# A change to a kernel

A Trainium2 kernel in raw Bass. Each change is traced through the code before it is run; then its result is given, and at the end why.

## The inputs

From the reference program:

~~~python
kernel_name = 'mk_macaron_d1_jaxref_r8_c119d0'
~~~

The reference program's inputs, by name, type and shape:

~~~text
L0_attn_hidden_states: float32 [4, 512, 256]
L0_attn_wq_a: float32 [256, 64]
L0_attn_q_a_norm_w: float32 [64]
L0_attn_wq_b: float32 [64, 2048]
L0_attn_wkv_a: float32 [256, 128]
L0_attn_kv_a_norm_w: float32 [64]
L0_attn_wkv_b: float32 [64, 2048]
L0_attn_wo: float32 [1024, 256]
L0_ffn_gate_kernel: float32 [256, 8]
L0_ffn_w0_kernel: float32 [8, 256, 512]
L0_ffn_w1_kernel: float32 [8, 256, 512]
L0_ffn_wo_kernel: float32 [8, 512, 256]
~~~

## The kernel

This version passes the check below. Parts that the changes do not touch are left out, as marked.

~~~python
import math
from contextlib import ExitStack, contextmanager
import numpy as np
import concourse.bass as bass
from concourse import mybir
F32 = mybir.dt.float32
I32 = mybir.dt.int32
U32 = mybir.dt.uint32
ALU = mybir.AluOpType
ACT = mybir.ActivationFunctionType
AX = mybir.AxisListType
P = 128
B, S, D = 4, 512, 256
T = B * S
NT = T // P
GT = S // P
NG = NT // GT
KC = D // P
E, TOPK, MLP = 8, 2, 512
MC = MLP // P
REGION = T + P
TILES = (T * TOPK + E * (P - 1)) // P
SPARE = TILES - T * TOPK // P
ROW = D + 2
SKIP = 1 << 20
WEXP = 2 * KC * MLP + MC * D
NH, HD, ROPE = 16, 64, 64
HALF = ROPE // 2
PAIRS = NH // 2
SCALE = (HD + ROPE) ** -0.5
VW = HD + 1
NPAIR = B * PAIRS
LN_EPS, RMS_EPS = 1e-5, 1e-6
# ... lines 34 to 46 left out
C_ID, C_UP, C_ONE = 0, P, 2 * P
C_IOTA = 3 * P
C_BASE = C_IOTA + E
C_J = C_BASE + E
C_STEP = C_J + TILES
C_HALF = C_STEP + NT
C_KCOS = C_HALF + NT
C_KSIN = C_KCOS + GT * HALF
C_COS = C_KSIN + GT * HALF
C_SIN = C_COS + S
C_ALL = C_SIN + S
def constants():
# ... lines 59 to 70 left out
    c[:, C_COS:C_SIN] = np.tile(cos.T, (4, 1))
    c[:, C_SIN:C_ALL] = np.tile(sin.T, (4, 1))
    ids = (np.arange(NT)[None, :] * P + np.arange(P)[:, None]).astype(np.int32)
    return c, ids
class Steps:
    def __init__(self, eng, sem):
        self.eng, self.sem, self.done, self.it = eng, sem, 0, 0
        self.per = 0
    @contextmanager
    def loop(self, i, times, per):
        start = self.done
        self.it, self.per = i, per
        yield
        assert self.done - start == per, (self.done - start, per)
        self.it, self.per, self.done = 0, 0, start + times * per
    def step(self, ins):
        ins.then_inc(self.sem, 1)
        self.done += 1
    def settle(self):
        self.eng.wait_ge(self.sem, self.it * self.per + self.done)
def build(nc, x_in, wq_a, qn_w, wq_b, wkv_a, kvn_w, wkv_b, wo, gate, w0, w1, wout, const, ids_in, out):
    xs = nc.dram_tensor("rows_by_expert", [E * REGION + SPARE * P, ROW], F32, kind="Internal").ap()
    xd = nc.dram_tensor("x_after_moe", [T, D], F32, kind="Internal").ap()
    atd = nc.dram_tensor("attended", [T, NH * HD], F32, kind="Internal").ap()
    ctx = ExitStack()
    with ctx:
        def sb(name, shape, dt=F32):
            return ctx.enter_context(nc.sbuf_tensor(name, shape, dt))
        def sem(name):
            return ctx.enter_context(nc.semaphore(name))
        def sems(name, n):
            return [sem(f"{name}{k}") for k in range(n)]
        bank = [ctx.enter_context(nc.psum_tensor(f"bank{k}", [P, 512], F32)) for k in range(8)]
        wall = sb("expert_weights", [P, E * WEXP])
        cst = sb("constants", [P, C_ALL])
        ids = sb("token_ids", [P, NT], I32)
        gate_sb = sb("gate_weights", [P, KC, E])
        wproj = sb("attention_in_weights", [P, KC, 3 * HD])
        norm_w = sb("latent_norm_weights", [HD, 2])
        rows = [sb(f"rows{u}", [P, GT, TOPK, ROW]) for u in range(2)]
        wpair = sb("query_weights", [HD, PAIRS, 3, P])
        wvo = sb("value_out_weights", [P, PAIRS, D])
        zrow = sb("empty_rows", [P, ROW])
        small = sb("small", [P, 1024])
        shared = sb("shared", [P, 8 * 256 + 13328])
        used = [0]
        def tiny(shape, dt=F32):
            n = int(np.prod(shape))
            v = small[:, used[0]:used[0] + n]
            used[0] += n
            assert used[0] <= 1024
            if dt != F32:
                v = v.bitcast(dt)
            names = "abcd"[:len(shape)]
            return v.rearrange(f"p ({' '.join(names)}) -> p {' '.join(names)}", **dict(zip(names, shape)))
        def area(at, shape, parts=P):
            n = int(np.prod(shape))
            v = shared[0:parts, at:at + n]
            names = "abcd"[:len(shape)]
            return v.rearrange(f"p ({' '.join(names)}) -> p {' '.join(names)}", **dict(zip(names, shape)))
        ident, upper, ones = (cst[:, c:c + P] for c in (C_ID, C_UP, C_ONE))
        iota_e = cst[:, C_IOTA:C_IOTA + E]
        region_at = cst[:, C_BASE:C_BASE + E]
        minus_half = cst[:, C_HALF:C_HALF + NT]
        kcos = cst[:, C_KCOS:C_KSIN].rearrange("p (t c) -> p t c", t=GT)
        ksin = cst[:, C_KSIN:C_COS].rearrange("p (t c) -> p t c", t=GT)
        qcos, qsin = cst[:, C_COS:C_SIN], cst[:, C_SIN:C_ALL]
        stats = tiny([GT, 6])
        mv = tiny([NT, 2])
        veps = tiny([NT])
        rstd = tiny([NT])
        logit = tiny([GT, E])
        top = tiny([GT, 8])
        topi = tiny([GT, 8], U32)
        topf = tiny([GT, TOPK])
        diff = tiny([GT])
        e2 = tiny([GT])
        den = tiny([GT])
        rden = tiny([GT])
        hot1, hot2 = tiny([GT, E]), tiny([GT, E])
        mask = tiny([GT, E])
        msum = tiny([E])
        carry = tiny([E])
        place = tiny([GT, E])
        pl1, pl2 = tiny([GT, E]), tiny([GT, E])
        slotf = tiny([TOPK, GT])
        slot = [tiny([TOPK, GT], U32) for _ in range(2)]
        cnt = tiny([E])
        over = tiny([E, NT])
        ntile = tiny([E])
        tend = tiny([E])
        zero8 = tiny([E])
        cnt_i = tiny([E], I32)
        texp = tiny([TILES])
        tfirst = tiny([TILES])
        trow = tiny([TILES])
        row_tab = tiny([TILES], I32)
        wcol_tab = tiny([TILES], I32)
        ssq = tiny([GT, 3])
        rvar = tiny([GT, 3])
        rrms = tiny([GT, 3])
        negmax = tiny([8])
        rsum = tiny([GT])
        xgroup = [area(u * GT * D, [GT, D]) for u in range(2)]
        xall = area(0, [NT, D])
        o = NT * D
        stage_q = area(o, [NH * 2 * HD], HD)
        stage_kv = area(o + 2048, [NH * 2 * HD], HD)
        stage_o = area(o + 4096, [NH, D], HD)
        qnT = area(o + 8192, [NH, HD], HD)
        knT = area(o + 9216, [NH, HD], HD)
        vT = area(o + 10240, [NH, HD], HD)
        o = 2 * GT * D
        ge_tab = area(o, [TILES, E])
        o = 2 * GT * D
        xslot = [area(o + k * ROW, [ROW]) for k in range(3)]
        o += 3 * ROW + 2
        xT = [area(o + k * D, [KC, P]) for k in range(3)]
        o += 3 * D
        gated = area(o, [MLP])
        inter = area(o + MLP, [MLP])
        interT = area(o + 2 * MLP, [MC, P])
        ysb = [area(o + 3 * MLP + k * D, [D]) for k in range(3)]
        o = 2 * GT * D
        kE = area(o, [B, S])
        kO = area(o + 2048, [B, S])
        vals = area(o + 4096, [B, GT, VW])
        o += 4096 + B * GT * VW
        cqT = area(o, [B, S])
        o += 2048
        m = o
        xnT = area(m, [KC, S])
        proj = area(m + 1024, [GT, 3 * HD])
        psq = area(m + 1792, [GT, 3 * HD])
        keys = area(m + 2560, [GT, 3 * HD])
        cqn = area(m + 3328, [GT, HD])
        rt = [area(m + 3584 + k * GT * HALF, [GT, HALF]) for k in range(4)]
        qs = [[area(m + (2 * par + hh) * S, [S]) for hh in range(2)] for par in range(2)]
        prob = [area(m + 2048 + k * S, [S]) for k in range(2)]
        probT = [area(m + 3072 + k * S, [S]) for k in range(2)]
        ropeA, ropeB = area(m + 4096, [S]), area(m + 4608, [S])
        att = [area(m + 5120 + k * S, [GT, P]) for k in range(2)]
        wcur = wproj[:, :, :].rearrange("p c n -> p (c n)").rearrange("p (a n) -> p a n", a=3)
        o = 2 * GT * D
        xTr = [wvo[:, 0:KC * S // D, :].rearrange("p a n -> p (a n)").rearrange("p (c n) -> p c n", c=KC),
               area(o, [KC, S])]
        attl = [area(o + 1024 + k * 1024, [8, P]) for k in range(2)]
        attT = [area(o + 3072 + k * 1024, [8, P]) for k in range(2)]
        const_in, x_in_sem = sem("const_in"), sems("x_group_in", NG)
        attw_in, moew_in, xd_copied, spare_zeroed = sem("attw_in"), sem("moew_in"), sem("xd_copied"), sem("spare_zeroed")
        zrow_ready = sem("zrow_ready")
        own_v, own_a, own_p = sem("own_v"), sem("own_a"), sem("own_p")
        veps_ready, rstd_ready = sems("veps_ready", 3), sems("rstd_ready", 3)
        xn_ready, xn_psum = sems("xn_ready", 3), sems("xn_psum", 3)
        xn_sb0, xn_sb1 = sems("xn_sb_a", 3), sems("xn_sb_b", 3)
        xn_copied = sems("xn_copied", 2)
        logits_psum, diff_ready, e2_ready = sems("logits_psum", 2), sems("diff_ready", 2), sems("e2_ready", 2)
        mask_ready, ranks_psum = sems("mask_ready", 2), sems("ranks_psum", 2)
        slots_ready = sems("slots_ready", 2)
        scattered = [sems(f"scattered{f}_", 2) for f in range(2)]
        carry_ready, counts_psum, tables_ready, tails_zeroed = sems("carry_ready", 2), sems("counts_psum", 2), sems("tables_ready", 2), sems("tails_zeroed", 2)
        slots_in = [sems(f"slots_in{f}_", 3) for f in range(2)]
        xt_psum, xt_sb = sems("xt_psum", 2), sems("xt_sb", 2)
        h0_psum, h1_psum = sems("h0_psum", 2), sems("h1_psum", 2)
        silu_ready, inter_ready = sems("silu_ready", 2), sems("inter_ready", 2)
        it_psum, it_sb = sems("it_psum", 2), sems("it_sb", 2)
        y_psum, y_sb = sems("y_psum", 2), sems("y_sb", 2)
        add_due = sems("add_due", 2)
        added = [sems(f"added{f}_", 3) for f in range(2)]
        scaled_w, wt_psum, wt_sb, zw_psum, vo_psum = sem("scaled_w"), sem("wt_psum"), sem("wt_sb"), sem("zw_psum"), sem("vo_psum")
        folded_w, wa_ready = sem("folded_w"), sem("wa_ready")
        xattn_in = sems("xattn_in", 2)
        proj_psum, proj_sb, var2_ready, rms_ready = sem("proj_psum"), sem("proj_sb"), sem("var2_ready"), sem("rms_ready")
        keys_ready, kT_psum, kE_sb, kO_sb = sem("keys_ready"), sem("kT_psum"), sem("kE_sb"), sem("kO_sb")
        wcur_ready, qa_psum, qb_psum, qz_psum = sem("wcur_ready"), sem("qa_psum"), sem("qb_psum"), sem("qz_psum")
        ropeA_sb, ropeB_sb, qz_sb, q_rope = sem("ropeA_sb"), sem("ropeB_sb"), sem("qz_sb"), sem("q_rope")
        s_psum, max_ready, exp_ready = sem("s_psum"), sem("max_ready"), sem("exp_ready")
        pT_psum, pT_even, pT_odd = sem("pT_psum"), sem("pT_even"), sem("pT_odd")
        o_psum, att_ready, att_stored = sem("o_psum"), sem("att_ready"), sems("att_stored", 2)
        x2in, attl_in = sems("x2in", 2), sems("attl_in", 2)
        aT_psum, aT_sb0, aT_sb1 = sem("aT_psum"), sem("aT_sb_a"), sem("aT_sb_b")
        wo_psum, x2_ready, out_stored = sem("wo_psum"), sem("x2_ready"), sems("out_stored", 2)
        block = ctx.enter_context(nc.Block())
        def in_turn(i, k):
            return i + k // 3 + 1
        @block.sync
        def _(sp):
            sp.dma_start(cst[:, :], const).then_inc(const_in, 16)
            sp.dma_start(ids[:, :], ids_in).then_inc(const_in, 16)
            sp.dma_start(gate_sb[:, :, :], gate.rearrange("(c p) e -> p c e", p=P)).then_inc(const_in, 16)
            for g in range(NG):
                sp.dma_start(xall[:, g * GT:(g + 1) * GT, :],
                             x_in[g].rearrange("(t p) d -> p t d", p=P)).then_inc(x_in_sem[g], 16)
            sp.dma_start(wproj[:, :, 0:2 * HD], wkv_a.rearrange("(c p) n -> p c n", p=P)).then_inc(attw_in, 16)
            sp.dma_start(wproj[:, :, 2 * HD:3 * HD], wq_a.rearrange("(c p) n -> p c n", p=P)).then_inc(attw_in, 16)
            sp.dma_start(norm_w[:, 0:1], qn_w.rearrange("(p a) -> p a", a=1)).then_inc(attw_in, 16)
            sp.dma_start(norm_w[:, 1:2], kvn_w.rearrange("(p a) -> p a", a=1)).then_inc(attw_in, 16)
            sp.dma_start(stage_q, wq_b).then_inc(attw_in, 16)
            sp.dma_start(stage_kv, wkv_b).then_inc(attw_in, 16)
            sp.dma_start(stage_o, wo.rearrange("(h v) n -> v h n", v=HD)).then_inc(attw_in, 16)
            for e in range(E):
                we = wall[:, e * WEXP:(e + 1) * WEXP]
                sp.dma_start(we[:, 0:KC * MLP].rearrange("p (c n) -> p c n", c=KC),
                             w0[e].rearrange("(c p) n -> p c n", p=P)).then_inc(moew_in, 16)
                sp.dma_start(we[:, KC * MLP:2 * KC * MLP].rearrange("p (c n) -> p c n", c=KC),
                             w1[e].rearrange("(c p) n -> p c n", p=P)).then_inc(moew_in, 16)
                sp.dma_start(we[:, 2 * KC * MLP:WEXP].rearrange("p (c n) -> p c n", c=MC),
                             wout[e].rearrange("(c p) n -> p c n", p=P)).then_inc(moew_in, 16)
            sp.dma_start(xd, x_in.rearrange("b s d -> (b s) d")).then_inc(xd_copied, 16)
            sp.wait_ge(zrow_ready, 2)
            for k in range(SPARE):
                at = E * REGION + k * P
                sp.dma_start(xs[at:at + P, :], zrow[:, :]).then_inc(spare_zeroed, 16)
            def moe(f):
                sp.wait_ge(tables_ready[f], 1)
                for e in range(E):
                    n = sp.value_load(cnt_i[0:1, e:e + 1], min_val=0, max_val=T)
                    sp.dma_start(xs[bass.ds(n + e * REGION, P), :], zrow[:, :]).then_inc(tails_zeroed[f], 16)
                if f == 0:
                    sp.wait_ge(spare_zeroed, 16 * SPARE)
                sp.wait_ge(tails_zeroed[f], 16 * E)
                for u in range(2):
                    sp.wait_ge(scattered[f][u], 16 * GT * TOPK * NG // 2)
                def turn(i):
                    for v in range(3):
                        at = sp.value_load(row_tab[0:1, bass.ds(i * 3 + v, 1)], min_val=0,
                                           max_val=E * REGION + (SPARE - 1) * P)
                        sp.wait_ge(added[f][v], i * 16)
                        sp.dma_start(xslot[v], xs[bass.ds(at, P), :]).then_inc(slots_in[f][v], 16)
                turn(0)
                with sp.Fori(1, TILES // 3) as i:
                    turn(i)
                for v in range(3):
                    sp.wait_ge(added[f][v], 16 * TILES // 3)
            moe(0)
            for i in range(NG // 2):
                for u in range(2):
                    sp.wait_ge(xn_ready[1], i * 2)
                    sp.dma_start(xgroup[u], xd[bass.ds((i * 2 + u) * S, S), :]
                                 .rearrange("(t p) d -> p t d", p=P)).then_inc(xattn_in[u], 16)
            with sp.Fori(0, NPAIR // 2) as i:
                for v in range(2):
                    p = i * 2 + v
                    row, col = sp.snap((p // PAIRS) * S), sp.snap((p % PAIRS) * P)
                    dst = atd[bass.ds(row, S), bass.ds(col, P)]
                    sp.wait_ge(att_ready, p * 2 + 2)
                    sp.dma_start(dst.rearrange("(t p) n -> p t n", p=P), att[v]).then_inc(att_stored[v], 16)
            for v in range(2):
                sp.wait_ge(att_stored[v], 16 * NPAIR // 2)
            for i in range(NG // 2):
                for u in range(2):
                    g = i * 2 + u
                    sp.wait_ge(out_stored[u], i * 16)
                    sp.wait_ge(xn_ready[2], i * 2)
                    sp.dma_start(xgroup[u], xd[bass.ds(g * S, S), :]
                                 .rearrange("(t p) d -> p t d", p=P)).then_inc(x2in[u], 16)
                    for j in range(GT):
                        k = g * GT + j
                        sp.wait_ge(aT_psum, g * GT * 2 + max(j - 1, 0) * 2)
                        sp.dma_start(attl[j % 2], atd[bass.ds(k * P, P), :]
                                     .rearrange("p (c n) -> p c n", n=P)).then_inc(attl_in[j % 2], 16)
                    sp.wait_ge(x2_ready, g * GT + GT)
                    sp.dma_start(out.rearrange("b s d -> (b s) d")[bass.ds(g * S, S), :]
                                 .rearrange("(t p) d -> p t d", p=P), xgroup[u]).then_inc(out_stored[u], 16)
            moe(1)
        @block.gpsimd
        def _(pool):
            own = Steps(pool, own_p)
            nc.gpsimd.memset(zrow[:, 0:D + 1], 0.0).then_inc(zrow_ready, 1)
            nc.gpsimd.memset(zrow[:, D + 1:ROW].bitcast(I32), SKIP).then_inc(zrow_ready, 1)
            def root(n, at, count):
                nc.gpsimd.tensor_tensor(rstd[:, bass.ds(at, count)], veps[:, bass.ds(at, count)],
                                        minus_half[:, 0:count], ALU.pow).then_inc(rstd_ready[n], 1)
            def scatter(f, i, u):
                pool.wait_ge(slots_ready[f], i * 2 + u + 1)
                pool.wait_ge(xn_copied[f], i * 2 + u + 1)
                for k in range(TOPK):
                    for j in range(GT):
                        nc.gpsimd.indirect_dma_start(
                            out=xs, out_offset=bass.IndirectOffsetOnAxis(ap=slot[u][:, k, j:j + 1], axis=0),
                            in_=rows[u][:, j, k, :], in_offset=None).then_inc(scattered[f][u], 16)
            def add_results(f, dst):
                def turn(i):
                    for v in range(3):
                        pool.wait_ge(y_sb[f], i * 3 + v + 1)
                        prev = (v - 1) % 3
                        pool.wait_ge(added[f][prev], (i + (v > 0)) * 16)
                        pool.sem_inc(add_due[f], 1)
                        nc.gpsimd.indirect_dma_start(
                            out=dst, out_offset=bass.IndirectOffsetOnAxis(
                                ap=xslot[v][:, D + 1:ROW].bitcast(U32), axis=0),
                            in_=ysb[v], in_offset=None, bounds_check=T - 1, oob_is_err=False,
                            compute_op=ALU.add).then_inc(added[f][v], 16)
                turn(0)
                with pool.Fori(1, TILES // 3) as i:
                    turn(i)
            pool.wait_ge(const_in, 48)
            pool.wait_ge(veps_ready[0], 1)
            root(0, 0, NT)
            for i in range(NG // 2):
                for u in range(2):
                    scatter(0, i, u)
            pool.wait_ge(xd_copied, 16)
            add_results(0, xd)
            for i in range(NG // 2):
                for u in range(2):
                    g = i * 2 + u
                    pool.wait_ge(veps_ready[1], g + 1)
                    root(1, 0, GT)
                    pool.wait_ge(var2_ready, g + 1)
                    nc.gpsimd.tensor_tensor(rrms, rvar, minus_half[:, 0:GT * 3].rearrange("p (a b) -> p a b", a=GT),
                                            ALU.pow).then_inc(rms_ready, 1)
            def load_pair(p, used):
                a = p % PAIRS if isinstance(p, int) else pool.snap(p % PAIRS)
                if used is not None:
                    pool.wait_ge(qz_psum, used)
                nc.gpsimd.tensor_copy(wcur[0:HD], wpair[:, bass.ds(a, 1), :, :]
                                      .rearrange("p a s n -> p (a s) n")).then_inc(wcur_ready, 1)
            def rope_sum(p, par):
                pool.wait_ge(ropeB_sb, p + 1)
                nc.gpsimd.tensor_tensor(qs[par][0][0:HD, :], ropeA[0:HD, :], ropeB[0:HD, :], ALU.add)
                nc.gpsimd.tensor_tensor(qs[par][1][HD:P, :], ropeA[HD:P, :], ropeB[HD:P, :],
                                        ALU.add).then_inc(q_rope, 1)
            pool.wait_ge(folded_w, 2)
            pool.wait_ge(wa_ready, 1)
            pool.wait_ge(kE_sb, 2 * B)
            own.step(nc.gpsimd.memset(wcur, 0.0))
            own.settle()
            load_pair(0, None)
            load_pair(1, 1)
            rope_sum(0, 0)
            def pair(p, par):
                load_pair(p + 2, p + 2)
                rope_sum(p + 1, 1 - par)
            pair(0, 0)
            with pool.Fori(0, NPAIR // 2 - 1) as i:
                for v in range(2):
                    pair(i * 2 + 1 + v, 1 - v)
            for i in range(NG // 2):
                for u in range(2):
                    g = i * 2 + u
                    pool.wait_ge(veps_ready[2], g + 1)
                    root(2, 0, GT)
                    scatter(1, i, u)
            for u in range(2):
                pool.wait_ge(out_stored[u], 16 * NG // 2)
            add_results(1, out.rearrange("b s d -> (b s) d"))
            for v in range(3):
                pool.wait_ge(added[1][v], 16 * TILES // 3)
        @block.scalar
        def _(act):
            own = Steps(act, own_a)
            def xn_out(n, g, u, dst, freed, copies):
                if copies:
                    act.wait_ge(xn_ready[n], g + 1)
                    nc.scalar.copy(rows[u][:, :, 1, 0:D], rows[u][:, :, 0, 0:D]).then_inc(xn_copied[n // 2], 1)
                act.wait_ge(xn_psum[n], g * 2 + 1)
                act.wait_ge(freed, g)
                nc.scalar.copy(dst[:, 0, :], bank[0][:, :]).then_inc(xn_sb0[n], 1)
            def route(f, i, u):
                g = i * 2 + u
                xn_out(2 * f, g, u, xTr[f], logits_psum[f], True)
                act.wait_ge(diff_ready[f], g + 1)
                nc.scalar.activation(e2, diff, ACT.Exp).then_inc(e2_ready[f], 1)
            for i in range(NG // 2):
                for u in range(2):
                    route(0, i, u)
            act.wait_ge(attw_in, 16 * 7)
            own.step(nc.scalar.activation(stage_q, stage_q, ACT.Copy, scale=norm_w[:, 0:1]))
            own.step(nc.scalar.activation(stage_kv, stage_kv, ACT.Copy, scale=norm_w[:, 1:2]))
            own.settle()
# ... lines 442 to 455 left out
            def moe(f):
                with act.Fori(0, TILES // 3) as i:
                    for v in range(3):
                        t = i * 3 + v
                        act.wait_ge(h0_psum[f], t + 1)
                        nc.scalar.activation(gated, bank[4][:, :], ACT.Silu).then_inc(silu_ready[f], 1)
                        act.wait_ge(it_psum[f], t + 1)
                        nc.scalar.copy(interT.rearrange("p c n -> p (c n)"), bank[6][:, :]).then_inc(it_sb[f], 1)
# ... lines 464 to 474 left out
            def exp(s, k):
                act.wait_ge(max_ready, s + 1)
                if k > 0:
                    act.wait_ge(pT_psum, s - 1)
                nc.scalar.activation(prob[k % 2], bank[k % 4][:, :], ACT.Exp,
                                     bias=negmax[:, k % 8:k % 8 + 1]).then_inc(exp_ready, 1)
            def queries_latent(p, par):
                act.wait_ge(qz_psum, p + 1)
                nc.scalar.copy(qs[par][0][HD:P, :], bank[7][HD:P, :])
                nc.scalar.copy(qs[par][1][0:HD, :], bank[7][0:HD, :]).then_inc(qz_sb, 1)
            def pair(p, par, last):
                for k in range(8):
                    s = p * 8 + k
                    if not (last and k == 7):
                        exp(s + 1, k + 1)
                    if k % 2:
                        act.wait_ge(pT_psum, s + 1)
                        nc.scalar.copy(probT[1], bank[5][:, :]).then_inc(pT_odd, 1)
                    if k == 4 and not last:
                        queries_latent(p + 1, 1 - par)
            queries_latent(0, 0)
# ... lines 496 to 511 left out
        def _(dve):
            own = Steps(dve, own_v)
            V = nc.vector
            def ln_stats(x, at, tiles, signal):
# ... lines 516 to 521 left out
                ins = V.tensor_scalar(veps[:, bass.ds(at, tiles)],
                                      mv[:, bass.ds(at, tiles), 1:2].rearrange("p a b -> p (a b)"),
                                      LN_EPS, None, ALU.add)
                if signal is None:
                    own.step(ins)
                else:
                    ins.then_inc(signal, 1)
            def ln_rows(n, x, at, g, u):
                for j in range(GT):
                    ins = V.tensor_scalar(rows[u][:, j, 0, 0:D], x[:, j, :],
                                          mv[:, bass.ds(at + j, 1), 0:1].rearrange("p a b -> p (a b)"),
                                          rstd[:, bass.ds(at + j, 1)], ALU.subtract, ALU.mult)
                ins.then_inc(xn_ready[n], 1)
            def route(f, x, i, u):
# ... lines 536 to 539 left out
                dve.wait_ge(xn_psum[2 * f], g * 2 + 2)
                V.tensor_copy(xTr[f][:, 1, :], bank[1][:, :]).then_inc(xn_sb1[2 * f], 1)
                dve.wait_ge(logits_psum[f], g + 1)
                own.step(V.tensor_copy(logit.rearrange("p t e -> p (t e)"), bank[2][:, 0:GT * E]))
                own.settle()
                for j in range(GT):
                    own.step(V.max(top[:, j, :], logit[:, j, :]))
                own.settle()
                for j in range(GT):
                    own.step(V.max_index(topi[:, j, :], top[:, j, :], logit[:, j, :]))
                own.settle()
                own.step(V.tensor_copy(topf, topi[:, :, 0:TOPK]))
                V.tensor_tensor(diff.unsqueeze(2), top[:, :, 1:2], top[:, :, 0:1], ALU.subtract).then_inc(diff_ready[f], 1)
                own.settle()
                iota_b = iota_e.unsqueeze(1).to_broadcast([P, GT, E])
                own.step(V.tensor_tensor(hot1, iota_b, topf[:, :, 0:1].to_broadcast([P, GT, E]), ALU.is_equal))
                own.step(V.tensor_tensor(hot2, iota_b, topf[:, :, 1:2].to_broadcast([P, GT, E]), ALU.is_equal))
                own.settle()
                V.tensor_tensor(mask, hot1, hot2, ALU.add).then_inc(mask_ready[f], 1)
                dve.wait_ge(e2_ready[f], g + 1)
                own.step(V.tensor_scalar(den, e2, 1.0, None, ALU.add))
                own.settle()
                own.step(V.reciprocal(rden, den))
                own.settle()
                V.tensor_scalar(rows[u][:, :, 0, D:D + 1], rden.unsqueeze(2), 0.5, None, ALU.mult)
                V.scalar_tensor_tensor(rows[u][:, :, 1, D:D + 1], e2.unsqueeze(2), 0.5, rden.unsqueeze(2),
                                       ALU.mult, ALU.mult)
                for k in range(TOPK):
                    own.step(V.tensor_copy(rows[u][:, :, k, D + 1:ROW].bitcast(I32),
                                           ids[:, bass.ds(g * GT, GT)].unsqueeze(2)))
                dve.wait_ge(ranks_psum[f], g + 1)
                own.step(V.tensor_reduce(msum, mask.rearrange("p t e -> p e t"), AX.X, ALU.add))
                own.step(V.tensor_tensor(place, bank[3][:, 0:GT * E].rearrange("p (t e) -> p t e", e=E),
                                         region_at.unsqueeze(1).to_broadcast([P, GT, E]), ALU.add))
                own.settle()
                V.tensor_tensor(carry, carry, msum, ALU.add).then_inc(carry_ready[f], 1)
                own.step(V.tensor_tensor(pl1, place, hot1, ALU.mult))
                own.step(V.tensor_tensor(pl2, place, hot2, ALU.mult))
                own.settle()
                own.step(V.tensor_reduce(slotf[:, 0, :], pl1, AX.X, ALU.add))
                own.step(V.tensor_reduce(slotf[:, 1, :], pl2, AX.X, ALU.add))
                own.settle()
                V.tensor_copy(slot[u], slotf).then_inc(slots_ready[f], 1)
            def tables(f):
                dve.wait_ge(counts_psum[f], 1)
                own.step(V.tensor_copy(cnt, bank[3][:, 0:E]))
                own.settle()
                own.step(V.tensor_copy(cnt_i, cnt))
                own.step(V.tensor_tensor(over, cnt.unsqueeze(2).to_broadcast([P, E, NT]),
                                         cst[:, C_STEP:C_STEP + NT].unsqueeze(1).to_broadcast([P, E, NT]), ALU.is_gt))
                own.settle()
                own.step(V.tensor_reduce(ntile, over, AX.X, ALU.add))
                own.settle()
                own.step(V.tensor_tensor_scan(tend, ntile, zero8, 0.0, ALU.add, ALU.add))
                own.settle()
                own.step(V.tensor_tensor(ge_tab, cst[:, C_J:C_J + TILES].unsqueeze(2).to_broadcast([P, TILES, E]),
                                         tend.unsqueeze(1).to_broadcast([P, TILES, E]), ALU.is_ge))
                own.settle()
                own.step(V.tensor_reduce(texp, ge_tab, AX.X, ALU.add))
                own.settle()
                own.step(V.tensor_tensor(ge_tab, ge_tab, ntile.unsqueeze(1).to_broadcast([P, TILES, E]), ALU.mult))
                own.settle()
                own.step(V.tensor_reduce(tfirst, ge_tab, AX.X, ALU.add))
                own.settle()
                own.step(V.tensor_tensor(tfirst, cst[:, C_J:C_J + TILES], tfirst, ALU.subtract))
                own.step(V.tensor_scalar(trow, texp, float(REGION), None, ALU.mult))
                own.settle()
                own.step(V.scalar_tensor_tensor(trow, tfirst, float(P), trow, ALU.mult, ALU.add))
                own.step(V.tensor_scalar(texp, texp, float(E - 1), float(WEXP), ALU.min, ALU.mult))
                own.settle()
                own.step(V.tensor_copy(row_tab, trow))
                V.tensor_copy(wcol_tab, texp).then_inc(tables_ready[f], 1)
            def moe(f):
                def xt(t, c, v):
                    dve.wait_ge(xt_psum[f], t + 1)
                    V.tensor_copy(xT[v].rearrange("p c n -> p (c n)"), bank[0][:, 0:D]).then_inc(xt_sb[f], 1)
                def multiply(t):
                    dve.wait_ge(h1_psum[f], t + 1)
                    dve.wait_ge(silu_ready[f], t + 1)
                    V.tensor_tensor(inter, gated, bank[5][:, :], ALU.mult).then_inc(inter_ready[f], 1)
                def scale(t, i, v):
                    dve.wait_ge(y_psum[f], t + 1)
                    dve.wait_ge(added[f][v], i * 16)
                    V.tensor_scalar(ysb[v], bank[7][:, 0:D], xslot[v][:, D:D + 1], None, ALU.mult).then_inc(y_sb[f], 1)
                xt(0, 0, 0)
                xt(1, 0, 1)
                multiply(0)
                def turn(i):
                    for v in range(3):
                        t = i * 3 + 1 + v
                        xt(t + 1, 0, (2 + v) % 3)
                        multiply(t)
                        scale(t - 1, i, v)
                turn(0)
                with dve.Fori(1, TILES // 3 - 1) as i:
                    turn(i)
                n = TILES // 3 - 1
                xt(3 * n + 2, 0, 2)
                multiply(3 * n + 1)
                scale(3 * n, n, 0)
                multiply(3 * n + 2)
                scale(3 * n + 1, n, 1)
                scale(3 * n + 2, n, 2)
            own.step(V.memset(carry, 0.0))
            own.step(V.memset(zero8, 0.0))
            dve.wait_ge(const_in, 48)
            for g in range(NG):
                dve.wait_ge(x_in_sem[g], 16)
                ln_stats(xall[:, g * GT:(g + 1) * GT, :], g * GT, GT, veps_ready[0] if g == NG - 1 else None)
            dve.wait_ge(rstd_ready[0], 1)
            for i in range(NG // 2):
                for u in range(2):
                    route(0, xall[:, (i * 2 + u) * GT:(i * 2 + u + 1) * GT, :], i, u)
            tables(0)
            dve.wait_ge(scaled_w, 1)
            q_rope_w = stage_q.rearrange("p (a h n) -> p a h n", a=PAIRS, h=2)
            for two in range(2):
                src = q_rope_w[:, :, :, HD + two:2 * HD:2]
                for hh in range(2):
                    at = hh * HD
                    V.tensor_copy(wpair[:, :, 0, at + two * HALF:at + (two + 1) * HALF], src[:, :, hh, :])
                    last = V.tensor_scalar(wpair[:, :, 1, at + (1 - two) * HALF:at + (2 - two) * HALF], src[:, :, hh, :],
                                           -1.0 if two else 1.0, None, ALU.mult)
            last.then_inc(wa_ready, 1)
            moe(0)
            own.step(V.memset(vals[:, :, :, HD:VW], 1.0))
            own.step(V.memset(cqT[HD:P, :, :], 0.0))
            for i in range(NG // 2):
                if True:
                    for u in range(2):
                        g = i * 2 + u
                        dve.wait_ge(xattn_in[u], i * 16 + 16)
                        ln_stats(xgroup[u], 0, GT, veps_ready[1])
                        dve.wait_ge(rstd_ready[1], g + 1)
                        ln_rows(1, xgroup[u], 0, g, u)
                        dve.wait_ge(xn_psum[1], g * 2 + 2)
                        V.tensor_copy(xnT[:, 1, :], bank[1][:, :]).then_inc(xn_sb1[1], 1)
                        dve.wait_ge(proj_psum, g + 1)
                        own.step(V.tensor_copy(proj[:, 2:4, :].rearrange("p t n -> p (t n)"), bank[3][:, 0:6 * HD]))
                        own.settle()
                        dve.wait_ge(proj_sb, g + 1)
                        own.step(V.tensor_tensor(psq, proj, proj, ALU.mult))
                        own.settle()
                        own.step(V.tensor_reduce(ssq, psq.rearrange("p t (a n) -> p t a n", a=3), AX.X, ALU.add))
                        own.settle()
                        V.tensor_scalar(rvar, ssq, 1.0 / HD, RMS_EPS, ALU.mult, ALU.add).then_inc(var2_ready, 1)
                        x1, x2 = proj[:, :, HD:2 * HD:2], proj[:, :, HD + 1:2 * HD:2]
                        own.step(V.tensor_tensor(rt[0], x1, kcos, ALU.mult))
                        own.step(V.tensor_tensor(rt[1], x2, ksin, ALU.mult))
                        own.step(V.tensor_tensor(rt[2], x2, kcos, ALU.mult))
                        own.step(V.tensor_tensor(rt[3], x1, ksin, ALU.mult))
                        own.settle()
                        for at in (0, 2 * HD):
                            own.step(V.tensor_tensor(keys[:, :, at:at + HALF], rt[0], rt[1], ALU.subtract))
                            own.step(V.tensor_tensor(keys[:, :, at + HALF:at + HD], rt[2], rt[3], ALU.add))
                        dve.wait_ge(rms_ready, g + 1)
                        r_kv = rrms[:, :, 0:1].to_broadcast([P, GT, HD])
                        own.step(V.tensor_tensor(cqn, proj[:, :, 2 * HD:3 * HD], rrms[:, :, 2:3].to_broadcast([P, GT, HD]), ALU.mult))
                        V.tensor_tensor(vals[:, bass.ds(g, 1), :, 0:HD].rearrange("p a t n -> p (a t) n"),
                                        proj[:, :, 0:HD], r_kv, ALU.mult)
                        V.tensor_tensor(keys[:, :, HD:2 * HD], proj[:, :, 0:HD], r_kv, ALU.mult).then_inc(keys_ready, 1)
                        dve.wait_ge(kT_psum, g + 1)
                        V.tensor_copy(kO[:, bass.ds(g, 1), :].rearrange("p a n -> p (a n)"), bank[5][:, :]).then_inc(kO_sb, 1)
            def row_max(s, k):
                dve.wait_ge(s_psum, s + 1)
                V.tensor_reduce(negmax[:, k % 8:k % 8 + 1], bank[k % 4][:, :], AX.X, ALU.max, negate=True).then_inc(max_ready, 1)
            def ropes(p, which):
                if which == 0:
                    dve.wait_ge(qa_psum, p + 1)
                    dve.wait_ge(q_rope, p)
                    V.tensor_tensor(ropeA, bank[7][:, :], qcos, ALU.mult).then_inc(ropeA_sb, 1)
                else:
                    dve.wait_ge(qb_psum, p + 1)
                    V.tensor_tensor(ropeB, bank[7][:, :], qsin, ALU.mult).then_inc(ropeB_sb, 1)
            def divide(p, par, hh, stored):
                dve.wait_ge(o_psum, p * 8 + 4 * hh + 4)
                if hh == 0:
                    dve.wait_ge(att_stored[par], stored)
                dve.wait_ge(att_ready, p * 2 + hh)
                o_v = bank[6][:, 0:GT * VW].rearrange("p (t n) -> p t n", n=VW)
                own.step(V.reciprocal(rsum.unsqueeze(2), o_v[:, :, HD:VW]))
                own.settle()
                V.tensor_tensor(att[par][:, :, hh * HD:(hh + 1) * HD], o_v[:, :, 0:HD],
                                rsum.unsqueeze(2).to_broadcast([P, GT, HD]), ALU.mult).then_inc(att_ready, 1)
            def pair(p, par, first, last, stored):
                for k in range(8):
                    s = p * 8 + k
                    if k % 2 == 0:
                        dve.wait_ge(pT_psum, s + 1)
                        V.tensor_copy(probT[0], bank[4][:, :]).then_inc(pT_even, 1)
                    if not (last and k >= 6):
                        row_max(s + 2, k + 2)
                    if k == 0 and not first:
                        divide(p - 1, 1 - par, 1, None)
                    if k == 4:
                        divide(p, par, 0, stored)
                    if k == 1 and not last:
                        ropes(p + 1, 0)
                    if k == 2 and not last:
                        ropes(p + 1, 1)
            ropes(0, 0)
# ... lines 741 to 750 left out
            pair(NPAIR - 1, 1, False, True, (NPAIR // 2 - 1) * 16)
            divide(NPAIR - 1, 1, 1, None)
            own.step(V.memset(carry, 0.0))
            own.settle()
# ... lines 755 to 772 left out
        def _(pe):
            mm, tr = nc.tensor.matmul, nc.tensor.transpose
            def xn_transpose(n, g, u):
                pe.wait_ge(xn_ready[n], g + 1)
                for c, freed in ((0, xn_sb0[n]), (1, xn_sb1[n])):
                    pe.wait_ge(freed, g)
                    for j in range(GT):
                        last = tr(bank[c][:, j * P:(j + 1) * P], rows[u][:, j, 0, c * P:(c + 1) * P], ident)
                    last.then_inc(xn_psum[n], 1)
                pe.wait_ge(xn_sb0[n], g + 1)
                pe.wait_ge(xn_sb1[n], g + 1)
# ... lines 784 to 800 left out
            def counts(f):
                pe.wait_ge(carry_ready[f], NG)
                mm(bank[3][:, 0:E], ones, carry, start=True, stop=True).then_inc(counts_psum[f], 1)
            def moe(f):
                def xt(t, i, v):
                    pe.wait_ge(slots_in[f][v], i * 16)
                    pe.wait_ge(xt_sb[f], t)
                    for c in range(KC):
                        last = tr(bank[0][:, c * P:(c + 1) * P], xslot[v][:, c * P:(c + 1) * P], ident)
                    last.then_inc(xt_psum[f], 1)
                def weights_of(t):
                    return pe.value_load(wcol_tab[0:1, bass.ds(t, 1)], min_val=0, max_val=(E - 1) * WEXP)
                def hidden(t, v, at, part):
                    b, signal = ((bank[4], h0_psum), (bank[5], h1_psum))[part]
                    if part == 0:
                        pe.wait_ge(xt_sb[f], t + 1)
                        pe.wait_ge(silu_ready[f], t)
                    else:
                        pe.wait_ge(inter_ready[f], t)
                    for c in range(KC):
                        last = mm(b[:, :], xT[v][:, c, :], wall[:, bass.ds(at + (part * KC + c) * MLP, MLP)],
                                  start=(c == 0), stop=(c == KC - 1))
                    last.then_inc(signal[f], 1)
                def inner_transpose(t):
                    pe.wait_ge(inter_ready[f], t + 1)
                    pe.wait_ge(it_sb[f], t)
                    for c in range(MC):
                        last = tr(bank[6][:, c * P:(c + 1) * P], inter[:, c * P:(c + 1) * P], ident)
                    last.then_inc(it_psum[f], 1)
                def outer(t, at):
                    pe.wait_ge(it_sb[f], t + 1)
                    pe.wait_ge(y_sb[f], t)
                    for c in range(MC):
                        last = mm(bank[7][:, 0:D], interT[:, c, :], wall[:, bass.ds(at + 2 * KC * MLP + c * D, D)],
                                  start=(c == 0), stop=(c == MC - 1))
                    last.then_inc(y_psum[f], 1)
# ... lines 837 to 844 left out
                def turn(i):
                    for v in range(3):
                        t = i * 3 + 1 + v
                        before, at = weights_of(t - 1), weights_of(t)
                        inner_transpose(t - 1)
                        hidden(t, (1 + v) % 3, at, 0)
                        xt(t + 1, i + 1 + (2 + v) // 3, (2 + v) % 3)
                        hidden(t, (1 + v) % 3, at, 1)
                        outer(t - 1, before)
# ... lines 854 to 913 left out
            def flat(v):
                return v.rearrange("p a n -> p (a n)")
            def queries(p, part):
                src = cqT[:, bass.ds(p // PAIRS, 1), :]
                if part == 0:
                    pe.wait_ge(wcur_ready, p + 1)
                    pe.wait_ge(qz_sb, p)
                else:
                    pe.wait_ge((ropeA_sb, ropeB_sb)[part - 1], p + 1)
                mm(bank[7][:, :], wcur[:, part, :], flat(src), start=True, stop=True)\
                    .then_inc((qa_psum, qb_psum, qz_psum)[part], 1)
            def scores(p, par, k):
                hh, qt = k // 4, k % 4
                if k == 0:
                    pe.wait_ge(q_rope, p + 1)
                    pe.wait_ge(qz_sb, p + 1)
                keys_t = (kE, kO)[hh]
                mm(bank[k % 4][:, :], qs[par][hh][:, qt * P:(qt + 1) * P], flat(keys_t[:, bass.ds(p // PAIRS, 1), :]),
                   start=True, stop=True).then_inc(s_psum, 1)
            def transposed(p, k):
                s = p * 8 + k
                pe.wait_ge(exp_ready, s + 1)
                pe.wait_ge((pT_even, pT_odd)[k % 2], p * 4 + k // 2)
                for c in range(GT):
                    last = tr(bank[4 + k % 2][:, c * P:(c + 1) * P], prob[k % 2][:, c * P:(c + 1) * P], ident)
                last.then_inc(pT_psum, 1)
            def attend(p, k):
                hh, qt = k // 4, k % 4
                pe.wait_ge((pT_even, pT_odd)[k % 2], p * 4 + k // 2 + 1)
                if qt == 0:
                    pe.wait_ge(att_ready, p * 2 + hh)
                for c in range(GT):
                    v = vals[:, bass.ds(p // PAIRS, 1), c, :].rearrange("p a n -> p (a n)")
                    last = mm(bank[6][:, qt * VW:(qt + 1) * VW], probT[k % 2][:, c * P:(c + 1) * P], v,
                              start=(c == 0), stop=(c == GT - 1))
                last.then_inc(o_psum, 1)
            def pair(p, par, first, last):
                for k in range(8):
                    transposed(p, k)
                    if k < 6:
                        scores(p, par, k + 2)
                    elif not last:
                        scores(p + 1, 1 - par, k - 6)
                    if k > 0:
                        attend(p, k - 1)
                    elif not first:
                        attend(p - 1, 7)
                    if k in (0, 2, 3) and not last:
                        queries(p + 1, {0: 0, 2: 1, 3: 2}[k])
            pe.wait_ge(kE_sb, 2 * B)
# ... lines 964 to 974 left out
            def att_transpose(g, i, j):
                t = g * GT + j
                pe.wait_ge(attl_in[j % 2], (g * 2 + j // 2 + 1) * 16)
                for half, freed in ((0, aT_sb0), (1, aT_sb1)):
                    pe.wait_ge(freed, t)
                    for c in range(4):
                        last = tr(bank[4 + half][:, c * P:(c + 1) * P], attl[j % 2][:, half * 4 + c, :], ident)
                    last.then_inc(aT_psum, 1)
# ... lines 983 to 997 left out
_INS = ["L0_attn_hidden_states", "L0_attn_wq_a", "L0_attn_q_a_norm_w", "L0_attn_wq_b", "L0_attn_wkv_a",
        "L0_attn_kv_a_norm_w", "L0_attn_wkv_b", "L0_attn_wo", "L0_ffn_gate_kernel", "L0_ffn_w0_kernel",
        "L0_ffn_w1_kernel", "L0_ffn_wo_kernel"]
def kernel(**inputs):
    import concourse.bacc as bacc
    from concourse.bass_utils import run_bass_kernel_spmd
    nc = bacc.Bacc("TRN2", target_bir_lowering=False, num_devices=1)
    const, ids = constants()
    arrays = {name: np.ascontiguousarray(inputs[name]) for name in _INS}
    arrays["const_tables"], arrays["token_ids_in"] = const, ids
    args = [nc.dram_tensor(n, a.shape, mybir.dt.from_np(a.dtype), kind="ExternalInput").ap() for n, a in arrays.items()]
    out = nc.dram_tensor("out", (B, S, D), F32, kind="ExternalOutput").ap()
    build(nc, *args, out)
    r = run_bass_kernel_spmd(nc, [arrays], core_ids=[0])
    return r.results[0]["out"]
~~~

## The check

Each version is built for the chip and then run in the instruction-level simulator with its race detector on. The run must end, and the outputs must be finite and agree with the reference within bounds. A version can fail by a data race, a semaphore race, a deadlock, NaN or inf, wrong values, a read of memory that it has not written, or a refusal by the build. The simulator fills memory that was never written with NaN and refuses most reads of bytes that still belong to an earlier tile.

## Change 1, to the kernel above

~~~diff
--- before.py
+++ after.py
@@ -166,6 +166,7 @@
         trow = tiny([TILES])
         row_tab = tiny([TILES], I32)
         wcol_tab = tiny([TILES], I32)
+        tag = [tiny([2]) for _ in range(3)]
         ssq = tiny([GT, 3])
         rvar = tiny([GT, 3])
         rrms = tiny([GT, 3])
@@ -235,6 +236,7 @@
         silu_ready, inter_ready = sems("silu_ready", 2), sems("inter_ready", 2)
         it_psum, it_sb = sems("it_psum", 2), sems("it_sb", 2)
         y_psum, y_sb = sems("y_psum", 2), sems("y_sb", 2)
+        tag_sb = sems("tag_sb", 2)
         add_due = sems("add_due", 2)
         added = [sems(f"added{f}_", 3) for f in range(2)]
         scaled_w, wt_psum, wt_sb, zw_psum, vo_psum = sem("scaled_w"), sem("wt_psum"), sem("wt_sb"), sem("zw_psum"), sem("vo_psum")
@@ -295,7 +297,8 @@
                     for v in range(3):
                         at = sp.value_load(row_tab[0:1, bass.ds(i * 3 + v, 1)], min_val=0,
                                            max_val=E * REGION + (SPARE - 1) * P)
-                        sp.wait_ge(added[f][v], i * 16)
+                        if not isinstance(i, int):
+                            sp.wait_ge(tag_sb[f], i * 3 + v - 2)
                         sp.dma_start(xslot[v], xs[bass.ds(at, P), :]).then_inc(slots_in[f][v], 16)
                 turn(0)
                 with sp.Fori(1, TILES // 3) as i:
@@ -358,7 +361,7 @@
                         pool.sem_inc(add_due[f], 1)
                         nc.gpsimd.indirect_dma_start(
                             out=dst, out_offset=bass.IndirectOffsetOnAxis(
-                                ap=xslot[v][:, D + 1:ROW].bitcast(U32), axis=0),
+                                ap=tag[v][:, 1:2].bitcast(U32), axis=0),
                             in_=ysb[v], in_offset=None, bounds_check=T - 1, oob_is_err=False,
                             compute_op=ALU.add).then_inc(added[f][v], 16)
                 turn(0)
@@ -617,18 +620,23 @@
                     dve.wait_ge(h1_psum[f], t + 1)
                     dve.wait_ge(silu_ready[f], t + 1)
                     V.tensor_tensor(inter, gated, bank[5][:, :], ALU.mult).then_inc(inter_ready[f], 1)
+                def keep_tag(t, i, v):
+                    dve.wait_ge(added[f][v], i * 16)
+                    V.tensor_copy(tag[v].bitcast(I32), xslot[v][:, D:ROW].bitcast(I32)).then_inc(tag_sb[f], 1)
                 def scale(t, i, v):
                     dve.wait_ge(y_psum[f], t + 1)
-                    dve.wait_ge(added[f][v], i * 16)
-                    V.tensor_scalar(ysb[v], bank[7][:, 0:D], xslot[v][:, D:D + 1], None, ALU.mult).then_inc(y_sb[f], 1)
+                    dve.wait_ge(tag_sb[f], t + 1)
+                    V.tensor_scalar(ysb[v], bank[7][:, 0:D], tag[v][:, 0:1], None, ALU.mult).then_inc(y_sb[f], 1)
                 xt(0, 0, 0)
                 xt(1, 0, 1)
                 multiply(0)
+                keep_tag(0, 0, 0)
                 def turn(i):
                     for v in range(3):
                         t = i * 3 + 1 + v
                         xt(t + 1, 0, (2 + v) % 3)
                         multiply(t)
+                        keep_tag(t, i + (1 + v) // 3, (1 + v) % 3)
                         scale(t - 1, i, v)
                 turn(0)
                 with dve.Fori(1, TILES // 3 - 1) as i:
@@ -636,8 +644,10 @@
                 n = TILES // 3 - 1
                 xt(3 * n + 2, 0, 2)
                 multiply(3 * n + 1)
+                keep_tag(3 * n + 1, n, 1)
                 scale(3 * n, n, 0)
                 multiply(3 * n + 2)
+                keep_tag(3 * n + 2, n, 2)
                 scale(3 * n + 1, n, 1)
                 scale(3 * n + 2, n, 2)
             own.step(V.memset(carry, 0.0))
~~~

### Trace

1. The hunks, in order.
 - `tag = [tiny([2]) for _ in range(3)]`: six new words of `small`.
 - `tag_sb = sems("tag_sb", 2)`: two semaphores, one for each MoE pass f.
 - SP `turn`: the wait on `added[f][v]` before reloading `xslot[v]` becomes `tag_sb[f] >= i*3+v-2`, and is skipped when i is an int.
 - Pool `add_results`: the offset operand moves from `xslot[v][:, D + 1:ROW]` to `tag[v][:, 1:2]`.
 - DVE: new `keep_tag`; `scale` reads `tag[v][:, 0:1]` and waits on `tag_sb` where it waited on `added`.
 - DVE loops: one `keep_tag` at the prologue, one per body trip before `scale`, two in the epilogue.

2. Space. GT=4, NT=16, E=8, and TILES=(4096+1016)//128=39. The `tiny` sizes before `tag` add up to 803 words: `over` is 128, and the five tables of 39 words take 608 to 803. Six more give 809, and the remainder ends at 857, under the asserted 1024. The semaphores number about 140, against the 256 on the core, of which some are reserved, so two more should fit.

3. Is each tile tagged exactly once, with the right slot? The prologue does tile 0, slot 0. In `turn(i)`, t=3i+1+v, the slot is (1+v)%3 and the count is i+(1+v)//3.
 - i=0: tiles 1, 2, 3 with slots 1, 2, 0 and counts 0, 0, 1.
 - i=5: tiles 16, 17, 18 with slots 1, 2, 0 and counts 5, 5, 6.
 - i=11 (the last, as `Fori(1, 12)`): tiles 34, 35, 36 with slots 1, 2, 0 and counts 11, 11, 12.
 - Epilogue, n=12: tiles 37 and 38, slots 1 and 2, count 12.
 Each is slot t%3 and count t//3, 39 increments in all, in tile order.

4. Can SP overwrite `xslot[v]` while it is still read? Load i of slot v brings tile 3i+v; the previous tenant is tile 3i+v-3, whose `keep_tag` makes `tag_sb` reach 3i+v-2. That is the waited value: tile 3 waits for 1, tile 20 for 18, tile 38 for 36. The remaining readers of the slot are the PE transposes of columns 0 to 255 and `keep_tag` itself. DVE runs `xt(t, ...)` before `keep_tag(t, ...)`, and `xt` waits `xt_psum[f] >= t+1`, which the last transpose increments on completion. The increment of `tag_sb` therefore follows both reads. The old readers of columns 256 and 257, `scale` and the Pool DMA, now use `tag`.

5. The first trip has no wait on SP. The old wait there was for `0`, which held back nothing, so `turn(0)` loses no order. For f=1 a separate `tag_sb[1]` starts at zero.

6. Does `keep_tag` read its slot after the load has landed? DVE has no wait on `slots_in`, but PE's `xt` waits `slots_in[f][v]` before transposing, and DVE's `xt` waits for that transpose. The chain reaches all 258 columns, as one DMA brings them.

7. Can two DMAs now share `slots_in[f][v]` in flight? The next load needs `keep_tag` of the previous tile, which follows PE passing its wait on the full count of 16. The increments of the two loads cannot mix.

8. Is `tag[v]` overwritten while Pool's DMA still reads offsets from it? `keep_tag(t, i, v)` waits `added[f][v] >= i*16`, the completion of all i earlier adds from that slot. For tile 3 that is 16, the add of tile 0; for tile 38 it is 192, the add of tile 35. The same wait protects `ysb[v]`, because `scale(t)` comes later on the same engine.

9. Does the reader see the new tag? `scale` for tile t waits `tag_sb[f] >= t+1`, so the same-engine read after write that the Trainium skill warns of on its Vector page is closed by a semaphore. `keep_tag(t+1)` may already have incremented, but it comes later in the same strict FIFO, so no other order of increments can meet the wait falsely. Pool waits `y_sb[f] >= t+1`, raised by `scale(t)`, hence after the tag write.

10. Does the earlier wait on `added` make a cycle? At DVE's step t, `keep_tag(t)` waits for the add of t-3, which needs `scale(t-3)`, done at step t-2. Pool's add of t-3 needs the add of t-4, whose scale is older still. For PE's `xt(t+1)`, SP needs `keep_tag(t-2)`, two DVE steps back. For t=3: `keep_tag(3)` needs the add of tile 0, and `scale(0)` ran at step 1. In the epilogue `keep_tag(38)` needs the add of 35, and `scale(35)` was issued in the last loop trip. No cycle follows.

11. Between the passes: the first `keep_tag` of f=1 waits for zero, while `tag` was last read by the adds of f=0. SP ends `moe(0)` with `sp.wait_ge(added[f][v], 16 * TILES // 3)`, 208 on every slot, before loading the attention input that DVE waits for through `xattn_in`. Those adds are complete.

12. Types. `keep_tag` copies both words as I32. The token number, or SKIP=2^20, is below 2^24 and stays exact in the Vector engine's fp32. The weight's bit pattern is near 2^30, so could it be damaged? The Trainium skill says integer operands are converted, exact only below 2^24. Even if the copy rounds, the spacing near 2^30 is 64 or 128, which shifts the weight by at most 64 of its last places, a relative 8e-6 or less. Zero stays zero. That is far from a wrong answer. The skill's copy trick with INT32 even speaks of the same bytes.

13. Operands: `tag[v][:, 0:1]` is a [P,1] fp32 scalar beside a PSUM input, and the offset is a [P,1] U32 in SBUF; both have the same form as before. Everything is 4-byte aligned. The left-out PE lines of `moe` are untouched by the diff.

14. Weighing: the riskiest new access is SP's earlier overwrite of `xslot[v]`, closed by `sp.wait_ge(tag_sb[f], i * 3 + v - 2)` together with `xt` preceding `keep_tag`. The integer copy of the weight remains a minor numerical doubt. No fault was met, so a pass is expected.

Verdict before the run: it passes the check (chance of passing: 93 in 100).

### Result

The version passed the check.

## Why change 1 passed

A near version failed with a data race:

~~~text
RaceCondition: Single-core race (core 0)
READ(small) without proper synchronization with prior op WRITE(small) which is DVE instruction #197, but this READ is only synchronized with DVE instructions through #196.
Prior Instruction I-1829 : DVE TensorCopy wait:S[added0_0]>=0 out=[dt.int32@small_set+803:[[1024, 128], [1, 2]]] in=[dt.int32@shared_set+2304:[[15376, 128], [1, 2]]]  update:S[tag_sb0]++1
[cut]
~~~

From that version to this one:

~~~diff
--- before.py
+++ after.py
@@ -626,4 +626,5 @@
                 def scale(t, i, v):
                     dve.wait_ge(y_psum[f], t + 1)
+                    dve.wait_ge(tag_sb[f], t + 1)
                     V.tensor_scalar(ysb[v], bank[7][:, 0:D], tag[v][:, 0:1], None, ALU.mult).then_inc(y_sb[f], 1)
                 xt(0, 0, 0)
~~~

One place that is easy to break is the new read after write on the Vector queue. `keep_tag` writes `tag[v]`, and `scale` later reads `tag[v][:, 0:1]` as its scalar operand on the same engine. `dve.wait_ge(tag_sb[f], t + 1)` in `scale` makes it safe: `keep_tag` raises `tag_sb` once per tile in tile order, so t + 1 means that tile t's tag is written.

The near version lacks only that line. Its message names the write as DVE instruction #197, a TensorCopy into `small_set+803` with `added0_0>=0` and `tag_sb0` incremented: `keep_tag(0, 0, 0)`. The reader is cut off; likely it is `scale(0, 0, 0)`. Without the line its wait on `y_psum` reaches back through the PE only to `multiply(0)`, likely #196, which stands just before `keep_tag(0, 0, 0)`.

The deciding rule is in the message and agrees with the Trainium skill's Vector page: queue order does not make a same-engine read after write safe. That page also measured that one intervening Vector operation removes the staleness, and such operations stand between here, so harm from the near version on a chip is doubtful (not run).

The earlier reload of `xslot[v]` holds through `sp.wait_ge(tag_sb[f], i * 3 + v - 2)`, since `xt` for a tile precedes its `keep_tag`.

The trace in hindsight. The forecast was right. Step 9 decided it: it names the `tag_sb` wait as what closes the same-engine read after write, the very line the near version lacks. Its words that `keep_tag(t+1)` "comes later in the same strict FIFO" are false if meant against `scale(t)`: `keep_tag(t + 1)` is queued before `scale(t)`, as `keep_tag(1)` is before `scale(0)`. The wait holds because it comes after `keep_tag(t)`, whose increment is number t + 1. The tables, waits 1, 18 and 36, counts 192 and 208, and the word total 857 recount correctly. Step 14 ranks the `xslot` reload as riskiest; the near run shows that the tag read breaks without its wait, and does not test the reload, so that ranking stays unsettled. The pass settles the reload order and the cycle question in the simulator; step 12's integer copy on a chip stays open (not run).

To carry over. When a change parks an operand in a new buffer written and read on the Vector engine, check that the reader's waits, or an explicit drain, cover that write itself, as a semaphore raised by it does; a wait through another engine may reach only the instruction before it.
